# A change to a kernel

A Trainium2 kernel in raw Bass. Each change is traced through the code before it is run; then its result is given, and at the end why.

## The inputs

From the reference program:

~~~python
kernel_name = 'mk_decoder_preln_d1_seqx_r4_e0f460'
~~~

The reference program's inputs, by name, type and shape:

~~~text
x: float32 [16, 256, 512]
ctx_2048: float32 [16, 256, 512]
L0_attn_q_w: float32 [512, 512]
L0_attn_q_b: float32 [512]
L0_attn_k_w: float32 [512, 512]
L0_attn_k_b: float32 [512]
L0_attn_v_w: float32 [512, 512]
L0_attn_v_b: float32 [512]
L0_attn_o_w: float32 [512, 512]
L0_attn_o_b: float32 [512]
L0_xattn_ssm_kernel: float32 [32, 512]
L0_xattn_D: float32 [32]
L0_ffn_w_gate_up: float32 [2816, 512]
L0_ffn_w_down: float32 [512, 1408]
~~~

## The kernel

This version passes the check below. Parts that the changes do not touch are left out, as marked.

~~~python
from contextlib import ExitStack
import concourse.bass as bass
from concourse import mybir
F32 = mybir.dt.float32
F32R = mybir.dt.float32r
F16 = mybir.dt.float16
BF16 = mybir.dt.bfloat16
ALU = mybir.AluOpType
ACT = mybir.ActivationFunctionType
AX_X = mybir.AxisListType.X
P = 128
B, S, D = 16, 256, 512
TT, DT = S // P, D // P
H, HD = 16, 32
HPT = P // HD
# ... lines 16 to 18 left out
VW = HD + 1
VP = HD + 2
NH, HJ = 32, 8
LT = D // P
HB = 8
PAIRS = HJ * (HJ + 1) // 2
WRAP = HJ + HJ // 2
I_FF = 1408
CH = [(0, 512), (512, 512), (1024, 384)]
IT = I_FF // P
QMAX, EPS_Q = 127.0, 1e-8
MAGIC = 1.5 * 2.0 ** 23
def reached(eng, sem, value):
    if not isinstance(value, int) or value > 0:
        eng.wait_ge(sem, value)
def alone(eng, sem):
    eng.wait_ge(sem, 1)
# ... lines 36 to 59 left out
    x1d = nc.dram_tensor("x_after_attention", (B, S, D), F32, kind="Internal").ap()
    with ExitStack() as top:
        eye_f = top.enter_context(nc.sbuf_tensor("eye_f", [P, P], F32))
        eye_b = top.enter_context(nc.sbuf_tensor("eye_b", [P, P], BF16))
# ... lines 64 to 67 left out
def attention(nc, ctx, x, wqT, wkT, wvT, woT, bq, bk, bv, bo, eye, mask, x1d, eye_f, eye_b):
    sb = lambda n, s, d: ctx.enter_context(nc.sbuf_tensor(n, s, d))
    ps = lambda n, s, d: ctx.enter_context(nc.psum_tensor(n, s, d))
    sem = lambda n: ctx.enter_context(nc.semaphore(n))
# ... lines 72 to 170 left out
    with nc.Block() as block:
# ... lines 172 to 255 left out
        def _(pe):
# ... lines 257 to 266 left out
            def job(i, p, n, k, jobs, step, bank, x_done):
# ... lines 268 to 275 left out
                if name == "A":
                    pe.wait_ge(attb_done, (i + off + 1) * HPT)
                    for t in range(DT):
                        mm = nc.tensor.transpose(bank[:, t * P:(t + 1) * P], att[1 - p][:, m, t * P:(t + 1) * P], eye_f[:])
                    mm.then_inc(g_full, 1)
                if name == "QK":
# ... lines 282 to 285 left out
                    for w, side in both:
                        mm = split3(bank[:, side * S:(side + 1) * S],
# ... lines 288 to 291 left out
                if name == "V":
                    q = (p + off) % 2
                    mm = split3(bank[:], lambda t: (xT_hi[q][:, t, m * P:(m + 1) * P], xT_lo[q][:, t, m * P:(m + 1) * P]),
# ... lines 295 to 297 left out
                if name == "O":
# ... lines 299 to 301 left out
                    mm = split3(bank[:], lambda t: (aT_hi[:, m, t, :], aT_lo[:, m, t, :]),
# ... lines 303 to 305 left out
            def scores(hn, h, p):
                reached(pe, exp_done, hn - 1)
                bank, (t, j) = s_ps[h % 2], divmod(h, HPT)
                for q0, w, at in ((0, P, 0), (P, S, P)):
                    nc.tensor.matmul(bank[:, at:at + w], q_st[p][:, j, t, q0:q0 + P], k_st[p][:, j, t, 0:w],
                                     start=True, stop=False)
                    mm = nc.tensor.matmul(bank[:, at + w - P:at + w], eye_b[:], mask_b[:], start=False, stop=True)
                mm.then_inc(s_full, 1)
            def turn(hn, h):
                pe.wait_ge(exp_done, hn + 1)
                reached(pe, plo_done, hn - 1)
                for c in range(3):
                    mm = nc.tensor.transpose(t_ps[h % 2][:, c * P:(c + 1) * P], prob[h % 2][:, c * P:(c + 1) * P], eye_f[:])
                mm.then_inc(t_full, 1)
            def values(hn, h, gn, p):
# ... lines 321 to 324 left out
                for q, tiles in ((0, ((0, 0),)), (1, ((0, 1), (1, 2)))):
                    dst = bank[:, (q * HPT + h % HPT) * VW:(q * HPT + h % HPT + 1) * VW]
                    for kt, c in tiles:
# ... lines 328 to 331 left out
                        mm = nc.tensor.matmul(dst, pl, v_hi[p][:, kt, h, 0:VW], start=False, stop=last)
# ... lines 333 to 369 left out
        def _(act):
# ... lines 371 to 388 left out
            def exps(hn, h):
                act.wait_ge(max_done, hn + 1)
                reached(act, t_full, hn - 1)
                for t, (at, w) in enumerate(((0, P), (P, S))):
                    ins = nc.scalar.activation(prob[h % 2][:, at:at + w], s_ps[h % 2][:, at:at + w], ACT.Exp,
                                               bias=negmax[:, h % 2, t:t + 1])
# ... lines 395 to 425 left out
        def _(dve):
            def low(i, p, n, job, bank, h):
                name, m, off, _, _ = job
                q = (p + off) % 2
                if name == "O":
# ... lines 431 to 433 left out
                    nc.vector.tensor_tensor(x_out[:, m, :], bank[:], x_res[:, m, :], ALU.add).then_inc(g_free, 1)
# ... lines 435 to 451 left out
            def row_stats(i):
                dve.wait_ge(x_loaded, 16 * (i + 1))
                for t in range(TT):
                    ins = nc.vector.bn_stats(stats[:, t, :], x_in[:, t, :])
                ins.then_inc(raw_stats, 1)
                alone(dve, raw_stats)
                dve.wait_ge(raw_stats, i + 1)
                for t in range(TT):
                    ins = nc.vector.bn_aggr(mv[:, t, :], stats[:, t, :])
                ins.then_inc(stats_done, 1)
            def normalise(i, after):
                dve.wait_ge(rstd_done, i + 1)
                reached(dve, g_full, after)
                for t in range(TT):
                    nc.vector.tensor_scalar(x_n[:, t, :], x_in[:, t, :], mv[:, t, 0:1], rstd[:, t:t + 1],
                                            ALU.subtract, ALU.mult).then_inc(xn_done, 1)
# ... lines 468 to 473 left out
            def prob_low(hn, h):
                dve.wait_ge(phi_done, hn + 1)
                nc.vector.tensor_tensor(pT_lo[h % 2][:], t_ps[h % 2][:, 0:PCOL], pT_hi[h % 2][:],
                                        ALU.subtract).then_inc(plo_done, 1)
            def divide(gn, g, p):
                dve.wait_ge(pv_done, (gn + 1) * HPT)
                o = o_ps[:, 0:TT * HPT * VW].rearrange("p (t h c) -> p t h c", t=TT, h=HPT)
                nc.vector.reciprocal(rsum[:, g % 2], o[:, :, :, HD]).then_inc(rsum_done, 1)
# ... lines 482 to 526 left out
            for k, j in enumerate(JOBS_END):
                low(B, 0, n0 + k, j, g_ps[(n0 + k) % G], h0 + his(JOBS_END, k))
def mixer(nc, ctx, x1d, ctxr, kerpad, dvec, w1, w2, anti, out, eye_f, eye_b):
    sb = lambda n, s, d: ctx.enter_context(nc.sbuf_tensor(n, s, d))
    ps = lambda n, s, d: ctx.enter_context(nc.psum_tensor(n, s, d))
    sem = lambda n: ctx.enter_context(nc.semaphore(n))
    OT1, OT2 = w1.shape[0] // P, w2.shape[0] // P
    w1T = sb("w1T", [P, DT, 2 * I_FF], BF16)
    w2T = sb("w2T", [P, IT, D], BF16)
    s1_b = sb("s1_b", [P, 2 * I_FF], F32)
    s2_b = sb("s2_b", [P, D], F32)
# ... lines 538 to 549 stand in the diff
    x_q = sb("x_q", [P, D], F32)
    qT = [sb(f"qT{p}", [P, LT, 2, WRAP * HB], F32) for p in range(2)]
    prod = [sb(f"prod{p}", [P, 2, HJ * HJ * HB], F32) for p in range(2)]
    tree4 = sb("tree4", [P, 2, 4 * HJ * HB], F32)
    tree2 = sb("tree2", [P, 2, 2 * HJ * HB], F32)
# ... lines 555 to 566 stand in the diff
    up = sb("up", [P, I_FF], F32)
    hid = sb("hid", [P, I_FF], F32)
# ... lines 569 to 577 stand in the diff
    f_ps = [ps(f"f_ps{p}", [P, 512], F32) for p in range(2)]
# ... lines 579 to 585 stand in the diff
    y_full, prod_done = sem("y_full"), sem("prod_done")
# ... lines 587 to 596 stand in the diff
        for r in range(4):
            body(r, r % 2)
# ... lines 599 to 605 stand in the diff
        @block.sync
# ... lines 607 to 618 stand in the diff
                sp.dma_start(toep[p][:], kerpad[bass.ds(h, 1)].rearrange("h p f -> p (h f)")).then_inc(toep_loaded[p], 16)
            def load_res(h):
                alone(sp, started)
                reached(sp, x2_done, h)
                for half in range(2):
                    sp.dma_start(x_r[half * 64:half * 64 + 64, :], tokens(x1d, h, half)).then_inc(res_in, 16)
# ... lines 625 to 643 stand in the diff
        def _(pe):
            def conv(h, p, lt):
                if lt == 0:
                    pe.wait_ge(kv_done, h + 1)
                    pe.wait_ge(toep_done, h + 1)
                reached(pe, prod_done, h * LT + lt - 1)
                for half in range(2):
                    for mt in range(lt + 1):
                        mm = nc.tensor.matmul(y_ps[lt % 2][:, half, 0:PAIRS * HB], toep[p][:, (lt - mt) * P:(lt - mt + 1) * P],
                                              kv[p][:, 2 * mt + half, :], start=mt == 0, stop=mt == lt)
                mm.then_inc(y_full, 1)
            def queries(h):
                pe.wait_ge(xq_done, h + 1)
                reached(pe, x2_done, h - 1)
                for t in range(LT):
                    mm = nc.tensor.transpose(a_ps[:, t * P:(t + 1) * P], x_q[:, t * P:(t + 1) * P], eye_f[:])
                mm.then_inc(qt_full, 1)
            def mixed(h, p):
                pe.wait_ge(yT_done, (h + 1) * LT)
                reached(pe, down_done, h - 1)
                pe.wait_ge(qt_done, h + 2 if not (isinstance(h, int) and h == NH - 1) else NH)
                for t in range(LT):
# ... lines 666 to 740 stand in the diff
                q = a_ps[:].rearrange("p (t a c) -> p t a c", t=LT, a=2)
                for a in range(2):
                    nc.scalar.copy(qT[p][:, :, a, 0:64], q[:, :, a])
                    ins = nc.scalar.copy(qT[p][:, :, a, 64:96], q[:, :, a, 0:32])
                ins.then_inc(qt_done, 1)
            def tokens_out(h):
# ... lines 747 to 768 stand in the diff
            def inv_std(done, h, mv, var, var_done, rstd, rstd_done):
                pool.wait_ge(done, h + 1)
                nc.gpsimd.tensor_tensor(var[:], mv[:, 1:2], eps2[:], ALU.add).then_inc(var_done, 1)
                pool.wait_ge(var_done, h + 1)
                nc.gpsimd.tensor_tensor(rstd[:], var[:], half_neg2[:], ALU.pow).then_inc(rstd_done, 1)
            def tree(h, p, lt):
                n, w = h * LT + lt + 1, HJ * HB
                pool.wait_ge(prod_done, n)
                pr = prod[lt % 2]
                nc.gpsimd.tensor_tensor(tree4[:], pr[:, :, 0:4 * w], pr[:, :, 4 * w:8 * w], ALU.add).then_inc(t4_done, 1)
                pool.wait_ge(t4_done, n)
                nc.gpsimd.tensor_tensor(tree2[:], tree4[:, :, 0:2 * w], tree4[:, :, 2 * w:4 * w], ALU.add).then_inc(t2_done, 1)
                pool.wait_ge(t2_done, n)
                if lt == 0:
                    reached(pool, yt_full, h - 1)
                nc.gpsimd.tensor_tensor(yT[p][:, lt, :].rearrange("p (a c) -> p a c", a=2), tree2[:, :, 0:w],
                                        tree2[:, :, w:2 * w], ALU.add).then_inc(yT_done, 1)
            def outs(h, p):
# ... lines 787 to 815 stand in the diff
            def row_stats(h, x, st, st_done, mv, mv_done):
                nc.vector.bn_stats(st[:], x[:]).then_inc(st_done, 1)
# ... lines 818 to 832 stand in the diff
                                               in1=toep[p][:, 0:P], op0=ALU.mult, op1=ALU.add).then_inc(toep_done, 1)
            def shifted(tile, n, d0, nd):
                w = HJ * HB
                ap = tile[:, :, None, 0:w].broadcast_to([P, n, nd, w])
# ... lines 837 to 846 stand in the diff
                    dve.wait_ge(qt_done, h + 1)
                reached(dve, t4_done, h * LT + lt - 1)
                w = HJ * HB
                y, q, o = y_ps[lt % 2], qT[p][:, lt], prod[lt % 2]
                y4 = y[:, :, 0:4 * w].rearrange("p a (d c) -> p a d c", d=4)
                o_slots = o[:].rearrange("p a (s b) -> p a s b", b=HB)
                nc.vector.tensor_tensor(o[:, :, 0:4 * w].rearrange("p a (d c) -> p a d c", d=4), y4,
                                        shifted(q, 2, 0, 4), ALU.mult)
                ap = o[:, :, 0:3 * w].rearrange("p a (d c) -> p a d c", d=3)
                dims = [list(a) for a in ap.ap]
                dims[2][0] = 9 * HB
                nc.vector.tensor_tensor(bass.AP(ap.tensor, ap.offset + 33 * HB, dims), y4[:, :, 1:4, :],
                                        q[:, :, None, 0:w].broadcast_to([P, 2, 3, w]), ALU.mult)
                y5 = y[:, :, 4 * w:4 * w + w // 2]
# ... lines 861 to 877 stand in the diff
                reached(dve, out_done, h - 1)
# ... lines 879 to 938 stand in the diff
        sem = lambda n: ctx.enter_context(nc.semaphore(n))
        n_all = OT1 + OT2
        raw1 = sb("raw1", [P, OT1, D], F32)
        raw2 = sb("raw2", [P, OT2, I_FF], F32)
        rows = [sb(f"rows{p}", [P, I_FF], F32) for p in range(2)]
        ints = [sb(f"ints{p}", [P, I_FF], BF16) for p in range(2)]
        ones = sb("ones", [P, P], F32)
        diag = [sb(f"diag{p}", [P, P], F32) for p in range(2)]
        wmax, scale, inv = (sb(n, [P, n_all], F32) for n in ("wmax", "scale", "inv"))
        turn_ps = [ps(f"turn_ps{p}", [P, 1024], BF16) for p in range(4)]
        sc_ps = [ps(f"sc_ps{p}", [P, 512], F32) for p in range(2)]
# ... lines 950 to 952 left out
        diag_done, spread, spread_out = sem("diag_done"), sem("spread"), sem("spread_out")
# ... lines 954 to 959 left out
        with nc.Block() as block:
            @block.sync
            def _(sp):
                for g in range(G1):
                    sp.dma_start(raw1[:, g * per:(g + 1) * per], w1[g * per * P:(g + 1) * per * P].rearrange("(t p) d -> p t d", p=P)).then_inc(loaded1, 16)
                    if g == 0:
                        sp.wait_ge(loaded1, 16)
                sp.dma_start(raw2[:], w2.rearrange("(t p) d -> p t d", p=P)).then_inc(loaded2, 16)
                sp.dma_start(anti_s[:], anti).then_inc(small, 16)
                sp.dma_start(d_b[:], dvec.broadcast_to([P, NH])).then_inc(small, 16)
                sp.wait_ge(small, 32)
# ... lines 971 to 976 stand in the diff
            def _(dve):
                groups = [(raw1[:, g * per:(g + 1) * per], g * per, per, loaded1, 16 * (g + 1)) for g in range(G1)]
                groups.append((raw2[:], OT1, OT2, loaded2, 16))
                def scales(k):
                    src, n0, n, s, v = groups[k]
                    cols = slice(n0, n0 + n)
                    dve.wait_ge(s, v)
                    nc.vector.tensor_reduce(wmax[:, cols], src, AX_X, ALU.max, apply_absolute_value=True).then_inc(max_done, 1)
                    dve.wait_ge(max_done, k + 1)
                    nc.vector.tensor_scalar(scale[:, cols], wmax[:, cols], 1.0 / QMAX, EPS_Q, ALU.mult, ALU.max).then_inc(scale_done, 1)
                    dve.wait_ge(scale_done, k + 1)
                    nc.vector.reciprocal(inv[:, cols], scale[:, cols]).then_inc(inv_done, 1)
                def take(k):
# ... lines 990 to 992 left out
                    dst = w1T[:, :, n * P:(n + 1) * P] if n < OT1 else w2T[:, b:b + nb, (n - OT1) * P:(n - OT1 + 1) * P]
                    nc.vector.tensor_copy(dst, src).then_inc(taken, 1)
                for n in range(n_all):
# ... lines 996 to 999 left out
                    nc.vector.tensor_scalar(ints[n % 2][:, 0:width(n)], rows[n % 2][:, 0:width(n)], MAGIC, None,
                                            ALU.subtract).then_inc(int_done, 1)
                    reached(dve, spread, n - 1)
                    nc.vector.tensor_scalar(diag[n % 2][:], eye_f[:], scale[:, n:n + 1], None, ALU.mult).then_inc(diag_done, 1)
                    if n > 0:
                        for k in range(first_piece[n - 1], first_piece[n]):
                            take(k)
                for k in range(first_piece[n_all - 1], len(pieces)):
                    take(k)
            @block.scalar
            def _(act):
# ... lines 1011 to 1017 stand in the diff
                    nc.scalar.activation(rows[n % 2][:, 0:width(n)], raw(n), ACT.Copy, bias=MAGIC,
                                         scale=inv[:, n:n + 1]).then_inc(row_done, 1)
                    if n > 0:
                        spread_copy(n - 1)
                spread_copy(n_all - 1)
            @block.tensor
            def _(pe):
                pe.wait_ge(ones_set, 1)
                for n in range(n_all):
                    pe.wait_ge(int_done, n + 1)
                    for k in range(first_piece[n], first_piece[n + 1]):
                        _, b, nb = pieces[k]
                        reached(pe, taken, k - 3)
                        for t in range(nb):
                            mm = nc.tensor.transpose(turn_ps[k % 4][:, t * P:(t + 1) * P], ints[n % 2][:, (b + t) * P:(b + t + 1) * P], eye_b[:])
                        mm.then_inc(turned, 1)
                    pe.wait_ge(diag_done, n + 1)
                    reached(pe, spread_out, n - 1)
                    nc.tensor.matmul(sc_ps[n % 2][:, 0:P], ones[:], diag[n % 2][:], start=True, stop=True).then_inc(spread, 1)
# ... lines 1037 to 1065 left out
~~~

## The check

Each version is built for the chip and then run in the instruction-level simulator with its race detector on. The run must end, and the outputs must be finite and agree with the reference within bounds. A version can fail by a data race, a semaphore race, a deadlock, NaN or inf, wrong values, a read of memory that it has not written, or a refusal by the build. The simulator fills memory that was never written with NaN and refuses most reads of bytes that still belong to an earlier tile.

## Change 1, to the kernel above

~~~diff
--- before.py
+++ after.py
@@ -538,12 +538,14 @@
     anti_s = sb("anti_s", [P, P], F32)
     d_b = sb("d_b", [P, NH], F32)
     half_neg2 = sb("half_neg2", [P, 1], F32)
+    minus_one = sb("minus_one", [P, 1], F32)
+    least = sb("least", [P, 1], F32)
     eps2 = sb("eps2", [P, 1], F32)
-    ffn_weights(nc, w1, w2, dvec, anti, w1T, w2T, s1_b, s2_b, anti_s, d_b, half_neg2, eps2, eye_f, eye_b, OT1, OT2)
+    ffn_weights(nc, w1, w2, dvec, anti, w1T, w2T, s1_b, s2_b, anti_s, d_b, half_neg2, minus_one, least, eps2, eye_f, eye_b, OT1, OT2)
     tokens = lambda t, h, half: t[half * HB:(half + 1) * HB, bass.ds(h * HJ, HJ), :].rearrange("b i d -> i b d")
-    x_ln = sb("x_ln", [P, D], F32)
+    x_ln = [sb(f"x_ln{p}", [P, D], F32) for p in range(2)]
     x_r = sb("x_r", [P, D], F32)
-    c_in = sb("c_in", [P, LT * 2, WRAP * HB], F32)
+    c_in = [sb(f"c_in{p}", [P, LT * 2, WRAP * HB], F32) for p in range(2)]
     toep = [sb(f"toep{p}", [P, D], F32) for p in range(2)]
     kv = [sb(f"kv{p}", [P, LT * 2, PAIRS * HB], F32) for p in range(2)]
     st2, mv2, var2, rstd2 = sb("st2", [P, 6], F32), sb("mv2", [P, 2], F32), sb("var2", [P, 1], F32), sb("rstd2", [P, 1], F32)
@@ -555,12 +557,12 @@
     yT = [sb(f"yT{p}", [P, LT, P], F32) for p in range(2)]
     x2 = [sb(f"x2_{p}", [P, D], F32) for p in range(2)]
     st3, mv3, var3, rstd3 = sb("st3", [P, 6], F32), sb("mv3", [P, 2], F32), sb("var3", [P, 1], F32), sb("rstd3", [P, 1], F32)
-    x_v = sb("x_v", [P, D], F32)
+    neg_mean = sb("neg_mean", [P, 1], F32)
+    x_c = sb("x_c", [P, D], F32)
     x_t = sb("x_t", [P, D], F32)
     x_i = sb("x_i", [P, D], BF16)
-    amax = sb("amax", [P, 1], F32)
+    amax, vmax, v_rec, x_mul = (sb(n, [P, 1], F32) for n in ("amax", "vmax", "v_rec", "x_mul"))
     sx = [sb(f"sx{p}", [P, 1], F32) for p in range(2)]
-    sx_inv = sb("sx_inv", [P, 1], F32)
     xiT = sb("xiT", [P, DT, P], BF16)
     gate = sb("gate", [P, I_FF], F32)
     silu = sb("silu", [P, I_FF], F32)
@@ -569,9 +571,8 @@
     hid_t = sb("hid_t", [P, I_FF], F32)
     hid_i = sb("hid_i", [P, I_FF], BF16)
     hiT = sb("hiT", [P, IT, P], BF16)
-    hmax, htmp = sb("hmax", [P, 1], F32), sb("htmp", [P, 1], F32)
-    sh = [sb(f"sh{p}", [P, 1], F32) for p in range(2)]
-    sh_rec, sh_inv = sb("sh_rec", [P, 1], F32), sb("sh_inv", [P, 1], F32)
+    hmax3, hmax = sb("hmax3", [P, len(CH)], F32), sb("hmax", [P, 1], F32)
+    sh, sh_rec, sh_inv = (sb(n, [P, 1], F32) for n in ("sh", "sh_rec", "sh_inv"))
     down = sb("down", [P, D], F32)
     y_out = sb("y_out", [P, D], F32)
     y_ps = [ps(f"y_ps{p}", [P, 2, 512], F32) for p in range(2)]
@@ -579,7 +580,8 @@
     a_ps = ps("a_ps", [P, 512], F32)
     b_ps = ps("b_ps", [P, 1024], BF16)
     started = sem("started")
-    ln_loaded, res_in, ctx_loaded, toep_loaded = sem("ln_loaded"), sem("res_in"), sem("ctx_loaded"), [sem(f"toep_loaded{p}") for p in range(2)]
+    ln_loaded, ctx_loaded, toep_loaded = ([sem(f"{n}{p}") for p in range(2)] for n in ("ln_loaded", "ctx_loaded", "toep_loaded"))
+    res_in = sem("res_in")
     st2_done, mv2_done, var2_done, rstd2_done, xq_done = (sem(n) for n in ("st2_done", "mv2_done", "var2_done", "rstd2_done", "xq_done"))
     kv_done, toep_done = sem("kv_done"), sem("toep_done")
     qt_full, qt_done = sem("qt_full"), sem("qt_done")
@@ -587,10 +589,12 @@
     t4_done, t2_done, yT_done = sem("t4_done"), sem("t2_done"), sem("yT_done")
     yt_full, x2_done = sem("yt_full"), sem("x2_done")
     st3_done, mv3_done, var3_done, rstd3_done = (sem(n) for n in ("st3_done", "mv3_done", "var3_done", "rstd3_done"))
-    xv_done, amax_done, sx_done, sxi_done, xt_done, xi_done = (sem(n) for n in ("xv_done", "amax_done", "sx_done", "sxi_done", "xt_done", "xi_done"))
+    nm_done, xc_done, amax_done, vmax_done, vrec_done, sx_done, xmul_done, xt_done, xi_done = (
+        sem(n) for n in ("nm_done", "xc_done", "amax_done", "vmax_done", "vrec_done", "sx_done", "xmul_done", "xt_done", "xi_done"))
     xi_full, xiT_done = sem("xi_full"), sem("xiT_done")
     f_full, gate_done, silu_done, up_done, hid_done = (sem(n) for n in ("f_full", "gate_done", "silu_done", "up_done", "hid_done"))
-    hmax_done, htmp_done, sh_done, shr_done, shi_done = (sem(n) for n in ("hmax_done", "htmp_done", "sh_done", "shr_done", "shi_done"))
+    hmax3_done, hmax_done, sh_done, shr_done, shi_done = (
+        sem(n) for n in ("hmax3_done", "hmax_done", "sh_done", "shr_done", "shi_done"))
     ht_done, hi_done, hi_full, hiT_done = sem("ht_done"), sem("hi_done"), sem("hi_full"), sem("hiT_done")
     d_full, down_done, out_done, out_stored = sem("d_full"), sem("down_done"), sem("out_done"), sem("out_stored")
     def rounds(eng, body):
@@ -599,7 +603,7 @@
         with eng.Fori(4, NH - 3, 2) as r:
             body(r, 0, loop=True)
             body(r + 1, 1, loop=True)
-        for r in range(NH - 2, NH + 2):
+        for r in range(NH - 2, NH + 3):
             body(r, r % 2)
     live = lambda h, loop: loop or (isinstance(h, int) and 0 <= h < NH)
     with nc.Block() as block:
@@ -607,12 +611,12 @@
         def _(sp):
             def load_prep(h, p):
                 alone(sp, started)
-                reached(sp, xq_done, h)
+                reached(sp, xq_done, h - 1)
                 for half in range(2):
-                    sp.dma_start(x_ln[half * 64:half * 64 + 64, :], tokens(x1d, h, half)).then_inc(ln_loaded, 16)
+                    sp.dma_start(x_ln[p][half * 64:half * 64 + 64, :], tokens(x1d, h, half)).then_inc(ln_loaded[p], 16)
                 alone(sp, started)
-                reached(sp, kv_done, h)
-                sp.dma_start(c_in[:], ctxr[bass.ds(h, 1)].rearrange("h p m c -> p (h m) c")).then_inc(ctx_loaded, 16)
+                reached(sp, kv_done, h - 1)
+                sp.dma_start(c_in[p][:], ctxr[bass.ds(h, 1)].rearrange("h p m c -> p (h m) c")).then_inc(ctx_loaded[p], 16)
             def load_toep(h, p):
                 alone(sp, started)
                 reached(sp, y_full, (h - 1) * LT)
@@ -625,19 +629,20 @@
             sp.sem_inc(started, 1)
             load_prep(0, 0)
             load_toep(0, 0)
+            load_prep(1, 1)
             load_res(0)
             def body(r, p, loop=False):
                 if live(r + 1, loop):
                     load_toep(r + 1, 1 - p)
-                if live(r + 1, loop):
-                    load_prep(r + 1, 1 - p)
+                if live(r + 2, loop):
+                    load_prep(r + 2, p)
+                if live(r - 3, loop):
+                    alone(sp, started)
+                    sp.wait_ge(out_done, r - 2)
+                    for half in range(2):
+                        sp.dma_start(tokens(out, r - 3, half), y_out[half * 64:half * 64 + 64, :]).then_inc(out_stored, 16)
                 if live(r, loop) and not (isinstance(r, int) and r == 0):
                     load_res(r)
-                if live(r - 2, loop):
-                    alone(sp, started)
-                    sp.wait_ge(out_done, r - 1)
-                    for half in range(2):
-                        sp.dma_start(tokens(out, r - 2, half), y_out[half * 64:half * 64 + 64, :]).then_inc(out_stored, 16)
             rounds(sp, body)
             sp.wait_ge(out_stored, 32 * NH)
         @block.tensor
@@ -666,75 +671,110 @@
                     mm = nc.tensor.transpose(a_ps[:, t * P:(t + 1) * P], yT[p][:, t, :], eye_f[:])
                 mm.then_inc(yt_full, 1)
             def hidden_turned(h, part):
-                if part == 0:
-                    pe.wait_ge(hi_done, h + 1)
-                    pe.wait_ge(xiT_done, h + 1)
+                pe.wait_ge(hi_done, h * 3 + part + 1)
+                if part == 1:
+                    pe.wait_ge(xiT_done, min(h + 2, NH) if isinstance(h, int) else h + 2)
+                    reached(pe, hiT_done, h * 3 - 1)
                 else:
-                    pe.wait_ge(hiT_done, h * 2 + 1)
-                for k, t in enumerate(range(8) if part == 0 else range(8, IT)):
-                    mm = nc.tensor.transpose(b_ps[:, k * P:(k + 1) * P], hid_i[:, t * P:(t + 1) * P], eye_b[:])
+                    reached(pe, hiT_done, h * 3 if part == 0 else h * 3 + 1)
+                half = 512 * (1 - part % 2)
+                for k, t in enumerate(range(4 * part, min(4 * part + 4, IT))):
+                    mm = nc.tensor.transpose(b_ps[:, half + k * P:half + (k + 1) * P], hid_i[:, t * P:(t + 1) * P], eye_b[:])
                 mm.then_inc(hi_full, 1)
             def tokens_turned(h):
                 pe.wait_ge(xi_done, h + 1)
-                reached(pe, hiT_done, h * 2)
+                reached(pe, hiT_done, h * 3 - 4)
                 for t in range(DT):
                     mm = nc.tensor.transpose(b_ps[:, t * P:(t + 1) * P], x_i[:, t * P:(t + 1) * P], eye_b[:])
                 mm.then_inc(xi_full, 1)
-            def gate_up(h):
-                pe.wait_ge(xiT_done, h + 1)
-                for c, (at, w) in enumerate(CH):
-                    for side, free in ((0, gate_done), (1, up_done)):
-                        reached(pe, free, h * 3 + c)
-                        for t in range(DT):
-                            mm = nc.tensor.matmul(f_ps[side][:, 0:w], xiT[:, t, :], w1T[:, t, side * I_FF + at:side * I_FF + at + w],
-                                                  start=t == 0, stop=t == DT - 1)
-                        mm.then_inc(f_full, 1)
-            def project_down(h):
-                pe.wait_ge(hiT_done, h * 2 + 2)
-                if isinstance(h, int):
-                    pe.wait_ge(qt_done, min(h + 4, NH))
-                    pe.wait_ge(x2_done, min(h + 2, NH))
-                else:
-                    pe.wait_ge(qt_done, h + 4)
-                for t in range(IT):
+            def gate_up(h, c):
+                at, w = CH[c]
+                if c == 0:
+                    pe.wait_ge(xiT_done, h + 1)
+                for side, free in ((0, gate_done), (1, up_done)):
+                    reached(pe, free, h * 3 + c)
+                    for t in range(DT):
+                        mm = nc.tensor.matmul(f_ps[side][:, 0:w], xiT[:, t, :], w1T[:, t, side * I_FF + at:side * I_FF + at + w],
+                                              start=t == 0, stop=t == DT - 1)
+                    mm.then_inc(f_full, 1)
+            def project_down(h, part):
+                pe.wait_ge(hiT_done, h * 3 + part + 1)
+                if part == 0:
+                    if isinstance(h, int):
+                        pe.wait_ge(qt_done, min(h + 4, NH))
+                        pe.wait_ge(x2_done, min(h + 2, NH))
+                    else:
+                        pe.wait_ge(qt_done, h + 4)
+                for t in range(4 * part, min(4 * part + 4, IT)):
                     mm = nc.tensor.matmul(a_ps[:], hiT[:, t, :], w2T[:, t, :], start=t == 0, stop=t == IT - 1)
-                mm.then_inc(d_full, 1)
+                if part == 2:
+                    mm.then_inc(d_full, 1)
             queries(0)
             def body(r, p, loop=False):
+                conv_live, down_live = live(r, loop), live(r - 2, loop)
+                if conv_live:
+                    conv(r, p, 0)
+                if down_live:
+                    gate_up(r - 2, 0)
+                if conv_live:
+                    conv(r, p, 1)
+                if down_live:
+                    gate_up(r - 2, 1)
                 if live(r - 1, loop):
                     mixed(r - 1, 1 - p)
-                if live(r, loop):
-                    conv(r, p, 0)
-                    conv(r, p, 1)
-                if live(r - 2, loop):
-                    hidden_turned(r - 2, 0)
-                if live(r, loop):
+                if down_live:
+                    gate_up(r - 2, 2)
+                if conv_live:
                     conv(r, p, 2)
-                if live(r - 2, loop):
-                    hidden_turned(r - 2, 1)
                 if live(r + 1, loop):
                     queries(r + 1)
-                if live(r, loop):
+                if conv_live:
                     conv(r, p, 3)
-                if live(r - 2, loop):
-                    project_down(r - 2)
                 if live(r - 1, loop):
                     tokens_turned(r - 1)
-                    gate_up(r - 1)
+                if down_live:
+                    hidden_turned(r - 2, 0)
+                    hidden_turned(r - 2, 1)
+                    project_down(r - 2, 0)
+                    hidden_turned(r - 2, 2)
+                    project_down(r - 2, 1)
+                    project_down(r - 2, 2)
             rounds(pe, body)
         @block.scalar
         def _(act):
-            def round_hidden(h, p):
-                act.wait_ge(shi_done, h + 1)
-                nc.scalar.activation(hid_t[:], hid[:], ACT.Copy, bias=MAGIC, scale=sh_inv[:, 0:1]).then_inc(ht_done, 1)
-                act.wait_ge(ht_done, h + 1)
-                reached(act, hi_full, h * 2)
-                nc.scalar.activation(hid_i[:], hid_t[:], ACT.Copy, bias=-MAGIC).then_inc(hi_done, 1)
+            def center(h, p):
+                act.wait_ge(nm_done, h + 1)
+                nc.scalar.activation(x_c[:], x2[p][:], ACT.Identity, bias=neg_mean[:, 0:1]).then_inc(xc_done, 1)
+            def round_tokens(h):
+                act.wait_ge(xmul_done, h + 1)
+                nc.scalar.activation(x_t[:], x_c[:], ACT.Copy, bias=MAGIC, scale=x_mul[:, 0:1]).then_inc(xt_done, 1)
+                act.wait_ge(xt_done, h + 1)
+                reached(act, xi_full, h)
+                nc.scalar.activation(x_i[:], x_t[:], ACT.Copy, bias=-MAGIC).then_inc(xi_done, 1)
+            def round_hidden(h):
+                def scaled(c):
+                    at, w = CH[c]
+                    if c == 0:
+                        act.wait_ge(shi_done, h + 1)
+                    nc.scalar.activation(hid_t[:, at:at + w], hid[:, at:at + w], ACT.Copy, bias=MAGIC,
+                                         scale=sh_inv[:, 0:1]).then_inc(ht_done, 1)
+                def whole(c):
+                    at, w = CH[c]
+                    act.wait_ge(ht_done, h * 3 + c + 1)
+                    reached(act, hi_full, h * 3 + c - 2)
+                    nc.scalar.activation(hid_i[:, at:at + w], hid_t[:, at:at + w], ACT.Copy, bias=-MAGIC).then_inc(hi_done, 1)
+                scaled(0)
+                scaled(1)
+                whole(0)
+                scaled(2)
+                whole(1)
+                whole(2)
             def hidden_out(h, part):
-                act.wait_ge(hi_full, h * 2 + part + 1)
+                act.wait_ge(hi_full, h * 3 + part + 1)
                 reached(act, d_full, h)
-                t0, n = ((0, 8), (8, IT - 8))[part]
-                nc.scalar.copy(hiT[:, t0:t0 + n, :], b_ps[:, 0:n * P].rearrange("p (t c) -> p t c", t=n)).then_inc(hiT_done, 1)
+                n, half = min(4, IT - 4 * part), 512 * (1 - part % 2)
+                nc.scalar.copy(hiT[:, 4 * part:4 * part + n, :],
+                               b_ps[:, half:half + n * P].rearrange("p (t c) -> p t c", t=n)).then_inc(hiT_done, 1)
             def queries_out(h, p):
                 act.wait_ge(qt_full, h + 1)
                 reached(act, prod_done, (h - 1) * LT)
@@ -747,22 +787,29 @@
                 act.wait_ge(xi_full, h + 1)
                 reached(act, f_full, h * 6)
                 nc.scalar.copy(xiT[:], b_ps[:, 0:D].rearrange("p (t c) -> p t c", t=DT)).then_inc(xiT_done, 1)
-            def silus(h, p):
-                for c, (at, w) in enumerate(CH):
-                    act.wait_ge(gate_done, h * 3 + c + 1)
-                    reached(act, hid_done, h * 3 + c - 2)
-                    nc.scalar.activation(silu[:, at:at + w], gate[:, at:at + w], ACT.Silu, scale=sx[p][:, 0:1]).then_inc(silu_done, 1)
+            def silus(h, p, c):
+                at, w = CH[c]
+                act.wait_ge(gate_done, h * 3 + c + 1)
+                reached(act, hid_done, h * 3 + c - 2)
+                nc.scalar.activation(silu[:, at:at + w], gate[:, at:at + w], ACT.Silu, scale=sx[p][:, 0:1]).then_inc(silu_done, 1)
             queries_out(0, 0)
             def body(r, p, loop=False):
                 if live(r - 2, loop):
-                    round_hidden(r - 2, p)
-                    hidden_out(r - 2, 0)
-                    hidden_out(r - 2, 1)
+                    for c in range(len(CH)):
+                        silus(r - 2, p, c)
+                if live(r - 1, loop):
+                    center(r - 1, 1 - p)
                 if live(r + 1, loop):
                     queries_out(r + 1, 1 - p)
                 if live(r - 1, loop):
+                    round_tokens(r - 1)
+                if live(r - 2, loop):
+                    round_hidden(r - 2)
+                if live(r - 1, loop):
                     tokens_out(r - 1)
-                    silus(r - 1, 1 - p)
+                if live(r - 2, loop):
+                    for part in range(3):
+                        hidden_out(r - 2, part)
             rounds(act, body)
         @block.gpsimd
         def _(pool):
@@ -787,29 +834,37 @@
                 pool.wait_ge(down_done, h + 1)
                 reached(pool, out_stored, h * 32)
                 nc.gpsimd.tensor_tensor(y_out[:], down[:], x2[p][:], ALU.add).then_inc(out_done, 1)
-            def hiddens(h):
-                for c, (at, w) in enumerate(CH):
-                    pool.wait_ge(silu_done, h * 3 + c + 1)
-                    pool.wait_ge(up_done, h * 3 + c + 1)
-                    if c == 0:
-                        reached(pool, ht_done, h)
-                    nc.gpsimd.tensor_tensor(hid[:, at:at + w], silu[:, at:at + w], up[:, at:at + w], ALU.mult).then_inc(hid_done, 1)
+            def hiddens(h, c):
+                at, w = CH[c]
+                pool.wait_ge(silu_done, h * 3 + c + 1)
+                pool.wait_ge(up_done, h * 3 + c + 1)
+                reached(pool, ht_done, h * 3 + c - 2)
+                nc.gpsimd.tensor_tensor(hid[:, at:at + w], silu[:, at:at + w], up[:, at:at + w], ALU.mult).then_inc(hid_done, 1)
+            def negate_mean(h):
+                pool.wait_ge(mv3_done, h + 1)
+                nc.gpsimd.tensor_tensor(neg_mean[:], mv3[:, 0:1], minus_one[:], ALU.mult).then_inc(nm_done, 1)
             inv_std(mv2_done, 0, mv2, var2, var2_done, rstd2, rstd2_done)
             def body(r, p, loop=False):
-                if live(r - 1, loop):
-                    inv_std(mv3_done, r - 1, mv3, var3, var3_done, rstd3, rstd3_done)
-                if live(r, loop):
-                    tree(r, p, 0)
+                conv_live, ffn_live = live(r, loop), live(r - 2, loop)
+                if live(r - 3, loop):
+                    outs(r - 3, 1 - p)
                 if live(r + 1, loop):
                     inv_std(mv2_done, r + 1, mv2, var2, var2_done, rstd2, rstd2_done)
-                if live(r, loop):
+                if conv_live:
+                    tree(r, p, 0)
+                if ffn_live:
+                    hiddens(r - 2, 0)
+                if conv_live:
                     tree(r, p, 1)
+                if live(r - 1, loop):
+                    negate_mean(r - 1)
+                    inv_std(mv3_done, r - 1, mv3, var3, var3_done, rstd3, rstd3_done)
+                if ffn_live:
+                    hiddens(r - 2, 1)
+                    hiddens(r - 2, 2)
+                if conv_live:
                     tree(r, p, 2)
                     tree(r, p, 3)
-                if live(r - 2, loop):
-                    outs(r - 2, p)
-                if live(r - 1, loop):
-                    hiddens(r - 1)
             rounds(pool, body)
         @block.vector
         def _(dve):
@@ -818,15 +873,16 @@
                 alone(dve, st_done)
                 dve.wait_ge(st_done, h + 1)
                 nc.vector.bn_aggr(mv[:], st[:]).then_inc(mv_done, 1)
+            def ln_stats(h, p):
+                dve.wait_ge(ln_loaded[p], 16 * (h + 2 - p))
+                row_stats(h, x_ln[p], st2, st2_done, mv2, mv2_done)
             def prepare(h, p):
-                dve.wait_ge(ln_loaded, 32 * (h + 1))
-                row_stats(h, x_ln, st2, st2_done, mv2, mv2_done)
-                dve.wait_ge(ctx_loaded, 16 * (h + 1))
-                w = HJ * HB
+                dve.wait_ge(ctx_loaded[p], 8 * (h + 2 - p))
+                w, c = HJ * HB, c_in[p]
                 nc.vector.tensor_tensor(kv[p][:, :, 0:4 * w].rearrange("p m (d c) -> p m d c", d=4),
-                                        c_in[:, :, None, 0:w].broadcast_to([P, 2 * LT, 4, w]),
-                                        shifted(c_in, 2 * LT, 0, 4), ALU.mult)
-                nc.vector.tensor_tensor(kv[p][:, :, 4 * w:], c_in[:, :, 0:w // 2], c_in[:, :, w // 2:w],
+                                        c[:, :, None, 0:w].broadcast_to([P, 2 * LT, 4, w]),
+                                        shifted(c, 2 * LT, 0, 4), ALU.mult)
+                nc.vector.tensor_tensor(kv[p][:, :, 4 * w:], c[:, :, 0:w // 2], c[:, :, w // 2:w],
                                         ALU.mult).then_inc(kv_done, 1)
                 dve.wait_ge(toep_loaded[p], 8 * (h + 2 - p))
                 nc.vector.scalar_tensor_tensor(out=toep[p][:, 0:P], in0=anti_s[:], scalar=d_b[:, bass.ds(h, 1)],
@@ -837,10 +893,10 @@
                 dims = [list(a) for a in ap.ap]
                 dims[2][0] = HB
                 return bass.AP(ap.tensor, ap.offset + d0 * HB, dims)
-            def normalise(h):
+            def normalise(h, p):
                 dve.wait_ge(rstd2_done, h + 1)
                 reached(dve, qt_full, h)
-                nc.vector.tensor_scalar(x_q[:], x_ln[:], mv2[:, 0:1], rstd2[:, 0:1], ALU.subtract, ALU.mult).then_inc(xq_done, 1)
+                nc.vector.tensor_scalar(x_q[:], x_ln[p][:], mv2[:, 0:1], rstd2[:, 0:1], ALU.subtract, ALU.mult).then_inc(xq_done, 1)
             def products(h, p, lt):
                 dve.wait_ge(y_full, h * LT + lt + 1)
                 if lt == 0:
@@ -861,17 +917,21 @@
                 nc.vector.tensor_tensor(o_slots[:, :, 32:60:9, :], y5.rearrange("p a (i b) -> p a i b", b=HB),
                                         q[:, :, w // 2:w].rearrange("p a (i b) -> p a i b", b=HB), ALU.mult)
                 nc.vector.tensor_tensor(o[:, :, 60 * HB:], y5, q[:, :, 0:w // 2], ALU.mult).then_inc(prod_done, 1)
+            def hidden_max(h, c):
+                at, w = CH[c]
+                dve.wait_ge(hid_done, h * 3 + c + 1)
+                nc.vector.tensor_reduce(hmax3[:, c:c + 1], hid[:, at:at + w], AX_X, ALU.max,
+                                        apply_absolute_value=True).then_inc(hmax3_done, 1)
             def hidden_scale(h, p):
-                dve.wait_ge(hid_done, 3 * (h + 1))
-                nc.vector.tensor_reduce(hmax[:], hid[:], AX_X, ALU.max, apply_absolute_value=True).then_inc(hmax_done, 1)
+                dve.wait_ge(hmax3_done, 3 * (h + 1))
+                nc.vector.tensor_reduce(hmax[:], hmax3[:], AX_X, ALU.max).then_inc(hmax_done, 1)
                 dve.wait_ge(hmax_done, h + 1)
-                nc.vector.tensor_scalar(htmp[:], hmax[:], sx[p][:, 0:1], 1.0 / QMAX, ALU.mult, ALU.mult).then_inc(htmp_done, 1)
-                dve.wait_ge(htmp_done, h + 1)
-                nc.vector.tensor_scalar(sh[p][:], htmp[:], EPS_Q, None, ALU.max).then_inc(sh_done, 1)
+                nc.vector.scalar_tensor_tensor(out=sh[:], in0=hmax[:], scalar=sx[p][:, 0:1], in1=least[:],
+                                               op0=ALU.mult, op1=ALU.max).then_inc(sh_done, 1)
                 dve.wait_ge(sh_done, h + 1)
-                nc.vector.reciprocal(sh_rec[:], sh[p][:]).then_inc(shr_done, 1)
+                nc.vector.reciprocal(sh_rec[:], sh[:]).then_inc(shr_done, 1)
                 dve.wait_ge(shr_done, h + 1)
-                nc.vector.tensor_tensor(sh_inv[:], sh_rec[:], sx[p][:], ALU.mult).then_inc(shi_done, 1)
+                nc.vector.tensor_scalar(sh_inv[:], sx[p][:], sh_rec[:, 0:1], QMAX, ALU.mult, ALU.mult).then_inc(shi_done, 1)
             def second_residual(h, p):
                 dve.wait_ge(yt_full, h + 1)
                 dve.wait_ge(res_in, 32 * (h + 1))
@@ -879,60 +939,74 @@
                 nc.vector.tensor_tensor(x2[p][:], a_ps[:], x_r[:], ALU.add).then_inc(x2_done, 1)
                 dve.wait_ge(x2_done, h + 1)
                 row_stats(h, x2[p], st3, st3_done, mv3, mv3_done)
-            def round_tokens(h, p):
+            def token_max(h):
+                dve.wait_ge(xc_done, h + 1)
+                nc.vector.tensor_reduce(amax[:], x_c[:], AX_X, ALU.max, apply_absolute_value=True).then_inc(amax_done, 1)
+            def token_scale(h, p):
+                dve.wait_ge(amax_done, h + 1)
                 dve.wait_ge(rstd3_done, h + 1)
-                nc.vector.tensor_scalar(x_v[:], x2[p][:], mv3[:, 0:1], rstd3[:, 0:1], ALU.subtract, ALU.mult).then_inc(xv_done, 1)
-                dve.wait_ge(xv_done, h + 1)
-                nc.vector.tensor_reduce(amax[:], x_v[:], AX_X, ALU.max, apply_absolute_value=True).then_inc(amax_done, 1)
-                dve.wait_ge(amax_done, h + 1)
-                nc.vector.tensor_scalar(sx[p][:], amax[:], 1.0 / QMAX, EPS_Q, ALU.mult, ALU.max).then_inc(sx_done, 1)
-                dve.wait_ge(sx_done, h + 1)
-                nc.vector.reciprocal(sx_inv[:], sx[p][:]).then_inc(sxi_done, 1)
-                dve.wait_ge(sxi_done, h + 1)
-                nc.vector.tensor_scalar(x_t[:], x_v[:], sx_inv[:, 0:1], MAGIC, ALU.mult, ALU.add).then_inc(xt_done, 1)
-                dve.wait_ge(xt_done, h + 1)
-                reached(dve, xi_full, h)
-                nc.vector.tensor_scalar(x_i[:], x_t[:], MAGIC, None, ALU.subtract).then_inc(xi_done, 1)
-            def down_scaled(h, p):
+                nc.vector.scalar_tensor_tensor(out=vmax[:], in0=amax[:], scalar=rstd3[:, 0:1], in1=least[:],
+                                               op0=ALU.mult, op1=ALU.max).then_inc(vmax_done, 1)
+                dve.wait_ge(vmax_done, h + 1)
+                nc.vector.reciprocal(v_rec[:], vmax[:]).then_inc(vrec_done, 1)
+                nc.vector.tensor_scalar(sx[p][:], vmax[:], 1.0 / QMAX, None, ALU.mult).then_inc(sx_done, 1)
+                dve.wait_ge(vrec_done, h + 1)
+                nc.vector.tensor_scalar(x_mul[:], rstd3[:], v_rec[:, 0:1], QMAX, ALU.mult, ALU.mult).then_inc(xmul_done, 1)
+            def down_scaled(h):
                 dve.wait_ge(d_full, h + 1)
                 reached(dve, out_done, h)
-                nc.vector.scalar_tensor_tensor(out=down[:], in0=a_ps[:], scalar=sh[p][:, 0:1], in1=s2_b[:],
+                nc.vector.scalar_tensor_tensor(out=down[:], in0=a_ps[:], scalar=sh[:, 0:1], in1=s2_b[:],
                                                op0=ALU.mult, op1=ALU.mult).then_inc(down_done, 1)
-            def gate_up_scaled(h):
-                for c, (at, w) in enumerate(CH):
-                    dve.wait_ge(f_full, h * 6 + 2 * c + 1)
-                    reached(dve, silu_done, h * 3 + c - 2)
-                    nc.vector.tensor_tensor(gate[:, at:at + w], f_ps[0][:, 0:w], s1_b[:, at:at + w], ALU.mult).then_inc(gate_done, 1)
-                    dve.wait_ge(f_full, h * 6 + 2 * c + 2)
-                    reached(dve, hid_done, h * 3 + c - 2)
-                    nc.vector.tensor_tensor(up[:, at:at + w], f_ps[1][:, 0:w], s1_b[:, I_FF + at:I_FF + at + w],
-                                            ALU.mult).then_inc(up_done, 1)
+            def gate_up_scaled(h, c):
+                at, w = CH[c]
+                dve.wait_ge(f_full, h * 6 + 2 * c + 1)
+                reached(dve, silu_done, h * 3 + c - 2)
+                nc.vector.tensor_tensor(gate[:, at:at + w], f_ps[0][:, 0:w], s1_b[:, at:at + w], ALU.mult).then_inc(gate_done, 1)
+                dve.wait_ge(f_full, h * 6 + 2 * c + 2)
+                reached(dve, hid_done, h * 3 + c - 2)
+                nc.vector.tensor_tensor(up[:, at:at + w], f_ps[1][:, 0:w], s1_b[:, I_FF + at:I_FF + at + w],
+                                        ALU.mult).then_inc(up_done, 1)
+            ln_stats(0, 0)
             prepare(0, 0)
-            normalise(0)
+            normalise(0, 0)
             def body(r, p, loop=False):
-                if live(r - 2, loop):
-                    hidden_scale(r - 2, p)
+                conv_live, ffn_live = live(r, loop), live(r - 2, loop)
+                if live(r - 3, loop):
+                    down_scaled(r - 3)
+                if live(r + 1, loop):
+                    ln_stats(r + 1, 1 - p)
+                if conv_live:
+                    products(r, p, 0)
+                if ffn_live:
+                    gate_up_scaled(r - 2, 0)
+                if live(r + 1, loop):
+                    normalise(r + 1, 1 - p)
+                if conv_live:
+                    products(r, p, 1)
+                if ffn_live:
+                    gate_up_scaled(r - 2, 1)
                 if live(r - 1, loop):
                     second_residual(r - 1, 1 - p)
-                if live(r, loop):
-                    products(r, p, 0)
+                if ffn_live:
+                    gate_up_scaled(r - 2, 2)
+                    hidden_max(r - 2, 0)
+                if live(r - 1, loop):
+                    token_max(r - 1)
+                if ffn_live:
+                    hidden_max(r - 2, 1)
+                if live(r - 1, loop):
+                    token_scale(r - 1, 1 - p)
+                if conv_live:
+                    products(r, p, 2)
+                if ffn_live:
+                    hidden_max(r - 2, 2)
+                    hidden_scale(r - 2, p)
                 if live(r + 1, loop):
                     prepare(r + 1, 1 - p)
-                if live(r - 1, loop):
-                    round_tokens(r - 1, 1 - p)
-                if live(r, loop):
-                    products(r, p, 1)
-                if live(r + 1, loop):
-                    normalise(r + 1)
-                if live(r, loop):
-                    products(r, p, 2)
+                if conv_live:
                     products(r, p, 3)
-                if live(r - 2, loop):
-                    down_scaled(r - 2, p)
-                if live(r - 1, loop):
-                    gate_up_scaled(r - 1)
             rounds(dve, body)
-def ffn_weights(nc, w1, w2, dvec, anti, w1T, w2T, s1_b, s2_b, anti_s, d_b, half_neg2, eps2, eye_f, eye_b, OT1, OT2):
+def ffn_weights(nc, w1, w2, dvec, anti, w1T, w2T, s1_b, s2_b, anti_s, d_b, half_neg2, minus_one, least, eps2, eye_f, eye_b, OT1, OT2):
     with ExitStack() as ctx:
         sb = lambda n, s, d: ctx.enter_context(nc.sbuf_tensor(n, s, d))
         ps = lambda n, s, d: ctx.enter_context(nc.psum_tensor(n, s, d))
@@ -971,6 +1045,8 @@
             @block.gpsimd
             def _(pool):
                 nc.gpsimd.memset(half_neg2[:], -0.5)
+                nc.gpsimd.memset(minus_one[:], -1.0)
+                nc.gpsimd.memset(least[:], QMAX * EPS_Q)
                 nc.gpsimd.memset(eps2[:], EPS_LN)
                 nc.gpsimd.memset(ones[:], 1.0).then_inc(ones_set, 1)
             @block.vector
@@ -1011,7 +1087,7 @@
                 def spread_copy(n):
                     act.wait_ge(spread, n + 1)
                     dst = s1_b[:, n * P:(n + 1) * P] if n < OT1 else s2_b[:, (n - OT1) * P:(n - OT1 + 1) * P]
-                    nc.scalar.copy(dst, sc_ps[n % 2][:, 0:P]).then_inc(spread_out, 1)
+                    nc.scalar.activation(dst, sc_ps[n % 2][:, 0:P], ACT.Copy, scale=1.0 if n < OT1 else 1.0 / QMAX).then_inc(spread_out, 1)
                 for n in range(n_all):
                     act.wait_ge(inv_done, min(n // per, 2) + 1)
                     reached(act, int_done, n - 1)
~~~

### Trace

1. The diff, hunk by hunk.
- New `minus_one`, `least`; `x_ln` and `c_in` doubled, with one load semaphore per slot.
- `x_v`, `sx_inv`, `htmp` removed; `neg_mean`, `x_c`, `vmax`, `v_rec`, `x_mul`, `hmax3` and a single `sh` added, with their semaphores.
- `rounds`: the tail runs to NH+2.
- SP: `load_prep` runs two trips ahead, and the store is at r-3.
- PE: `hidden_turned` in 3 parts on alternating halves of `b_ps`; `gate_up` per chunk; `project_down` in 3 parts; new order.
- ACT: `center`, `round_tokens`, chunked `round_hidden`, 3-part `hidden_out`.
- Pool: chunked `hiddens`, `negate_mean`, `outs` at r-3.
- DVE: `ln_stats`, `hidden_max`, `token_max`, `token_scale`, new order.
- `ffn_weights`: two memsets, and `s2_b` scaled by 1/QMAX.

2. Trips. `range(4)` gives r=0..3, `Fori(4, 29, 2)` gives r=4..29, and the tail gives 30..34. With r-3 live at r=34 (h=31), every h is stored. The final wait for `out_stored` 32·32 is met.

3. Load semaphores. `ln_loaded[p]` gains 32 per load. The wait `16 * (h + 2 - p)` is 32 for h=0, 32 for h=1 and 64 for h=2, which are full counts. `ctx_loaded` gives 16, 16, 32 in the same way. `load_prep(h)` waits for `xq_done` h-1, which is `normalise(h-2)`, the last reader of slot p. It also waits for `kv_done` h-1, which is `prepare(h-2)`. Both slots are free before they are refilled, and each semaphore carries one load group at a time.

4. Size of `b_ps`. It is `[P, 1024]` BF16, so 2048 bytes per partition. The Trainium skill, "PSUM — Partial Sum Buffer", gives a bank as 2 KiB. The PSUM total of the mixer is `y_ps` 2×2 banks, `f_ps` 2, `a_ps` 1 and `b_ps` 1, which fills all 8 banks. So `b_ps` is one bank. Its halves 0:512 and 512:1024 are columns of that same bank, on all 128 partitions.

5. `hidden_turned` and `hidden_out` for h=0, run at r=2. With `half = 512 * (1 - part % 2)`, part 0 uses columns 512:1024, part 1 uses 0:512 and part 2 uses 512:896.
- PE part 0 waits for `hi_done` ≥1. `reached(hiT_done, 0)` is skipped. It writes 512:1024 and raises `hi_full` to 1.
- PE part 1 waits for `hi_done` ≥2 and `xiT_done` ≥2. `reached(pe, hiT_done, h * 3 - 1)` is -1 and is skipped. It writes 0:512.
- ACT `hidden_out(0, 0)` waits for `hi_full` ≥1, then reads 512:1024.

Does anything order the part 1 transposes against that ACT read? ACT runs `round_hidden(0)`, `tokens_out(1)`, `hidden_out(0,0)` in that order. `tokens_out(1)` raises `xiT_done` to 2 when it completes. That one increment releases PE part 1, while ACT goes straight on to `hidden_out(0,0)`. Its wait on `hi_full` ≥1 depends only on part 0, and `d_full` 0 is skipped. Part 1 does not wait for `hiT_done` ≥1, and the copy does not wait for `hi_full` ≥2. The two are unordered and start at nearly the same moment.

The same page states that two engines on one bank and quadrant collide even at disjoint columns. It says the guard must be by bank, not by address. This is a PE write against an ACT read in one bank.

6. A middle trip, h=10. Part 1 waits for `hiT_done` ≥29, which is part 1 of h=9. The copy of part 0 of h=10 is increment 31, so it is not awaited. Part 2 waits for ≥31 and writes 512:896 while `hidden_out(10,1)`, increment 32, may be reading 0:512. The removed code had `pe.wait_ge(hiT_done, h * 2 + 1)` before its second part, which kept PE off the bank until the copy was done. For h=31 the picture is the same: part 1 waits for ≥92 and the copy of part 0 is increment 94.

7. Does an earlier conflict exist in the same bank? At r=1 `tokens_turned(0)` writes 0:512 and `tokens_out(0)` reads it after `xi_full` 1, with no hidden work live. At r=2 PE runs `tokens_turned(1)` and then `hidden_turned(0,0)`, which waits only for `hi_done` ≥1. ACT's `tokens_out(1)` reads `b_ps[:, 0:D]` after `xi_full` ≥2. Part 0 has no wait on `xiT_done`, whereas the old part 0 had one. The write to 512:1024 is therefore unordered with that read too. This is the first such pair in program order.

8. Byte-level reuse of `b_ps`. `tokens_turned(h)` waits for `hiT_done` ≥ 3h-4. For h=2 that is 2, the copy of part 1 of h=0, which is the last reader of 0:512. It runs behind `project_down(0,2)`, which waited for `hiT_done` ≥3. Part 0 of h waits for 3h, which is part 2 of h-1, the last reader of 512:896. By address every reuse is guarded, and only the bank is shared.

9. Deadlock at r=2.
- PE `gate_up(0,0)` needs `xiT_done` 1, given by ACT at r=1.
- `mixed(1)` needs `qt_done` 3, from `queries_out(2)` at ACT r=1, and `yT_done` 8, from Pool r=1.
- `queries(3)` needs `normalise(3)`, early in DVE r=2.
- ACT `center(1)` needs `negate_mean(1)`, which follows `second_residual(1)`, which needs `mixed(1)`. DVE runs `gate_up_scaled(0,2)` after it, yet ACT's `silus(0,2)` stands before `center`. `second_residual` needs nothing from ACT r=2, so this resolves.
- `project_down(0,0)` needs `qt_done` 4, from `queries_out(3)`, earlier in ACT r=2.

No cycle appears in this trip.

10. `a_ps`. `queries(r+1)` must follow `second_residual(r-1)`. Its own wait `x2_done` ≥ h-1 = r is exactly that increment. `mixed(r-1)` waits for `down_done` ≥ r-2, which is `down_scaled(r-3)`, first in DVE's trip r. The three parts of `project_down` run with no other `a_ps` write between them, and `start` is set only at t=0.

11. New scalars.
- `sh` is read by `down_scaled(r-3)` and rewritten by `hidden_scale(r-2)` later on DVE. The chain passes through `out_done`-independent waits such as `hmax_done`, with many DVE instructions between. Whether a same-engine write after a read is flagged is something the Trainium skill does not say.
- `sx[p]`: `silus(h)` has no wait on `sx_done`. It follows `round_tokens(h)`, which waited for `xmul_done`, raised by the DVE instruction after the `sx` write.
- `minus_one` and `least` are set in the earlier block, beside `eps2`.

12. Values. `sx` = max(amax·rstd, 127e-8)/127 matches the old scale, and `x_mul` = rstd·127/vmax. `sh` is now 127 times the old value. `sh_inv` = sx·127/sh compensates for that, and `s2_b`/127 corrects `down`. The arithmetic agrees with the old code. SBUF grows by about 5 KiB; the total cannot be formed from the printed lines.

13. Weighing. The counts, the values and the progress of the engines check out. The PE writes and ACT reads of the single bank `b_ps` are left unordered from r=2 on, in every trip (steps 5 to 7). This holds on every schedule, and it ranks above the possible same-engine scalar hazards of step 11. The forecast is a PSUM bank conflict, reported as a data race at r=2.

Verdict before the run: it fails with a data race (chance of passing: 10 in 100).

### Result

The version failed with a data race.

~~~text
PsumBankConflict: PSUM bank conflict (core 0): Activation READ(b_ps) and the earlier PE WRITE(b_ps) both use PSUM bank 7, partitions 0-31, and nothing orders them: the earlier instruction is PE instruction #6934 and engine Activation is only synchronized with PE instructions through #6930.
Prior Instruction I-6726 :  PE Matmult out=[dt.bfloat16@b_ps_set+896:[[1024, 128], [1, 128]]] in=[dt.bfloat16@eye_b_set:[[128, 128], [1, 128]], dt.bfloat16@hid_i_set+384:[[1408, 128], [1, 128]]] start_tensor_calc=True stop_tensor_calc=True is_transpose=True tile_size=(128, 128) tile_position=(0, 0)  update:S[hi_full]++1
Current Instruction I-7555 : ACT TensorCopy wait:S[f_full]>=6 out=[dt.bfloat16@xiT_set:[[512, 128], [1, 512]]] in=[dt.bfloat16@b_ps_set:[[1024, 128], [1, 512]]]  update:S[xiT_done]++1
~~~

## Trying a fix

Step 7 found it: Activation I-7555 is `tokens_out(1)`; PE I-6726, #6934, ends `hidden_turned(0, 0)`, beyond #6930. Steps 5 and 6 give the later pairs. Each part must wait for the preceding copy out of bank 7: `xiT_done` before part 0, `hiT_done` at `h * 3 + part` throughout.

~~~diff
--- before.py
+++ after.py
@@ -673,9 +673,7 @@
             def hidden_turned(h, part):
                 pe.wait_ge(hi_done, h * 3 + part + 1)
-                if part == 1:
+                if part == 0:
                     pe.wait_ge(xiT_done, min(h + 2, NH) if isinstance(h, int) else h + 2)
-                    reached(pe, hiT_done, h * 3 - 1)
-                else:
-                    reached(pe, hiT_done, h * 3 if part == 0 else h * 3 + 1)
+                reached(pe, hiT_done, h * 3 + part)
                 half = 512 * (1 - part % 2)
                 for k, t in enumerate(range(4 * part, min(4 * part + 4, IT))):
~~~

Writes and copies of `b_ps` now alternate. `tokens_turned` already follows the last copy through `project_down(h, 2)`. The awaited `tokens_out` needs only `xi_full` and `f_full` from earlier PE work, and `hidden_out(h, part)` needs no later part, so no cycle appears; the last trip's `xiT_done` is capped at NH. The remaining risk is a second fault, in scalars or in `a_ps`, that the first one hid; none shows in the printed lines. Chance of passing: 86 in 100.

The patched version passed the check.

The pass confirms the cause: with those waits the race report is gone. It is a cure, and the order added is what one bank requires; the price is that the two halves of `b_ps` no longer overlap a write with a copy. "needs only `xi_full` and `f_full`" is too narrow: `tokens_out` also stands behind `round_hidden` in ACT's order, itself released by `shi_done`. The hunk on part against part was not tested alone, and the patched version was not run on a chip.

## Why change 1 failed

The Trainium skill, "PSUM — Partial Sum Buffer", decides the case: PSUM must be guarded by bank and quadrant, not by address.

Before the change, part 0 had `pe.wait_ge(xiT_done, h + 1)`, and `tokens_turned` came after `project_down` in the trip, behind both copies.

A chip would be harmed when the two overlap: by that page, status 1004 and mostly wrong data for the reader.

The trace in hindsight. Step 4 fixed the single bank, and step 7 named the reported pair.

One false phrase, in step 13: "from r=2 on, in every trip". `hidden_turned` is live for r=2..33 only; r=34 has none, and the pair of step 7 ends at r=32.

The second fault, steps 5 and 6, follows from the code but no run reported it; the patched version orders it as well. The `sh` and `sx` lines of step 11 are unchanged in the patched version, which passed.

To carry over. When a change double-buffers inside one PSUM tensor by column halves, compute its bytes per partition; if the halves share a 2 KiB bank, check that each PE write is ordered, one way or the other, against every other engine's access to that bank in the same 32-partition quadrants, including accesses to the other half.
